# A change to a kernel

A Trainium2 kernel in raw Bass. Each change is traced through the code before it is run; then its result is given, and at the end why.

## The inputs

From the reference program:

~~~python
kernel_name = 'mk_flamingo_gated_d2_seqx_r4_350b77'
~~~

The reference program's inputs, by name, type and shape:

~~~text
x: float32 [8, 112, 256]
ctx_1024: float32 [8, 375, 256]
g_xattn: float32 [2]
g_ffn: float32 [2]
L0_xattn_gamma_x: float32 [256]
L0_xattn_beta_x: float32 [256]
L0_xattn_gamma_l: float32 [256]
L0_xattn_beta_l: float32 [256]
L0_xattn_Wq: float32 [256, 512]
L0_xattn_Wkv: float32 [256, 1024]
L0_xattn_Wo: float32 [512, 256]
L0_ffn_gate_w: float32 [256, 8]
L0_ffn_bias: float32 [8]
L0_ffn_up_w: float32 [8, 256, 1024]
L0_ffn_up_b: float32 [8, 1024]
L0_ffn_down_w: float32 [8, 1024, 256]
L0_ffn_down_b: float32 [8, 256]
L0_ffn_sw_up: float32 [256, 1024]
L0_ffn_sb_up: float32 [1024]
L0_ffn_sw_down: float32 [1024, 256]
L0_ffn_sb_down: float32 [256]
L1_xattn_Wq: float32 [256, 256]
L1_xattn_bq: float32 [256]
L1_xattn_Wk: float32 [256, 256]
L1_xattn_bk: float32 [256]
L1_xattn_Wv: float32 [256, 256]
L1_xattn_bv: float32 [256]
L1_xattn_Wo: float32 [256, 256]
L1_xattn_bo: float32 [256]
L1_ffn_sim_matrix: float32 [256, 16]
L1_ffn_gates: float32 [16]
L1_ffn_q_proj: float32 [16, 256, 64]
L1_ffn_k_proj: float32 [16, 256, 64]
L1_ffn_v_proj: float32 [16, 256, 64]
L1_ffn_o_proj: float32 [16, 64, 256]
~~~

## The kernel

This version passes the check below. Parts that the changes do not touch are left out, as marked.

~~~python
from contextlib import ExitStack
import numpy as np
import concourse.bass as bass
from concourse import mybir
F32 = mybir.dt.float32
F32R = mybir.dt.float32r
ALU = mybir.AluOpType
ACT = mybir.ActivationFunctionType
AX = mybir.AxisListType.X
P = 128
B, TQ, D = 8, 112, 256
TK = 375
TOK = B * TQ
KC = D // P
CR = TK // 3
# ... lines 16 to 20 left out
FM = FF // P
SLOT = P
NTILE = (2 * TOK - E0) // SLOT + E0
H1, DH1 = 16, 16
E1, DH2 = 16, 64
EPS = 1e-5
def positive(v):
    return not isinstance(v, int) or v > 0
def hold(eng, waits_seen):
    eng.sem_inc(waits_seen, 1)
def build(nc, a, out, xs, ys):
    ctx = ExitStack()
    with ctx:
        def sb(name, shape, dt=F32):
            return ctx.enter_context(nc.sbuf_tensor(name, shape, dt))
        def sem(name):
            return ctx.enter_context(nc.semaphore(name))
        ps = ctx.enter_context(nc.psum_tensor("ps", [P, 8, 512], F32))
# ... lines 39 to 46 left out
        mhalf = sb("mhalf", [P, 32])
        phalf = sb("phalf", [P, 32])
        x = sb("x", [TQ, B, D])
        xn = sb("xn", [TQ, B, D])
        xnT = sb("xnT", [P, KC, TOK])
        OT = sb("OT", [P, 4, TOK])
        gate = sb("gate", [P, 4])
        tgate = sb("tgate", [P, 4])
        affine = sb("affine", [P, 4, KC])
        st6 = sb("st6", [TQ, B, 6])
        mv = sb("mv", [TQ, B, 2])
        veps = sb("veps", [TQ, B])
        rstd = sb("rstd", [TQ, B])
# ... lines 60 to 62 left out
        wbuf0 = sb("wbuf0", [P, 2 * FM * D])
        acc = sb("acc", [TQ, B, D])
        rt = sb("rt", [TQ, 11, B * E0])
        rs1 = sb("rs1", [TQ, 8, B])
# ... lines 67 to 73 left out
        before = sb("before", [TQ, TQ])
# ... lines 75 to 82 left out
        sloti = sb("sloti", [TQ, 2 * B], mybir.dt.int32)
        own = sb("own", [1, NTILE, E0])
        ownf = sb("ownf", [1, 2 * NTILE])
        owni = sb("owni", [1, 2 * NTILE], mybir.dt.int32)
# ... lines 87 to 94 stand in the diff
        gates = sb("gates", [P, E1])
        sgate = sb("sgate", [P, E1])
        rw = sb("rw", [TQ, B, E1])
        st6c = sb("st6c", [CR, 3, 6])
        mvc = sb("mvc", [CR, 3, 2])
        vepsc = sb("vepsc", [CR, 3])
        rstdc = sb("rstdc", [CR, 3])
# ... lines 102 to 105 left out
        ARENA = 27648
        arena = sb("arena", [P, ARENA])
        def layout(start, *shapes):
            views, at = [], start
            for shape in shapes:
                n = int(np.prod(shape[1:]))
                names = " ".join("abcd"[:len(shape) - 1])
                v = arena[0:shape[0], at:at + n].rearrange(
                    f"p ({names}) -> p {names}", **dict(zip("abcd", shape[1:])))
                views.append(v)
                at += n
            assert at <= ARENA, at
            return views
        (wq, wkv, wo, cx_0, cx_1, hat_0, hat_1, kvin_0, kvin_1, kaug_0, kaug_1, v_0, v_1, qa_0, qa_1, probs, pT,
         ) = layout(0, [P, KC, H0, P], [P, KC, 1024], [P, 4, D], [CR, 3, D], [CR, 3, D],
                    [CR, 3, D], [CR, 3, D], [P, KC, NKP0], [P, KC, NKP0], [P, H0, NKP0], [P, H0, NKP0],
# ... lines 122 to 134 stand in the diff
        xb = (xb_0, xb_1)
        (wd, wu_0, wu_1, wu_2, wdc_0, wdc_1) = layout(
            0, [P, E0, FM * D], [P, KC, FF], [P, KC, FF], [P, KC, FF], [P, FM, D], [P, FM, D])
# ... lines 138 to 144 stand in the diff
        xg = flat[:, 2048:2816].rearrange("p (k n) -> p k n", k=3)
        xgT = flat[:, 2816:3328].rearrange("p (k c n) -> p k c n", k=2, c=KC)
        s_const, s_x, s_w0, s_small, s_w1, s_wF = (sem(n) for n in (
            "consts_loaded", "x_loaded", "w_l0_loaded", "small_loaded", "w_l1_loaded", "w_l1ffn_loaded"))
        s_cx = [sem("ctx_loaded_even"), sem("ctx_loaded_odd")]
        s_fill = sem("constants_made")
        s_seen = sem("waits_seen")
        s_tanh = sem("gates_tanh")
        s_stat, s_rstd, s_xn = sem("stats_done"), sem("rstd_done"), sem("xn_done")
        s_xt, s_xte = sem("xn_transposed"), sem("xnT_ready")
        s_op = sem("outproj_done")
        s_cst, s_cstat, s_crstd, s_hat, s_lat = (sem(n) for n in (
            "ctx_partial_stats", "ctx_stats", "ctx_rstd", "ctx_normed", "latents_in"))
        s_link_v, s_link_p, s_link_a = sem("vector_chain"), sem("pool_chain"), sem("scalar_chain")
        def ring(tag):
            return {n: sem(f"{tag}_{n}") for n in (
                "t1", "q", "k", "v", "t1e", "qe", "ke", "ve", "s", "max", "exp", "rinv",
                "norm", "pt", "pte", "pv", "ote")}
        L0, L1 = ring("l0"), ring("l1")
        s_qt = sem("l1_q_biased")
        s_rlog = sem("router_logits")
        s_rexp, s_rz = sem("router_exp"), sem("router_z")
        s_route = sem("router_weights")
        s_shw, s_wd = sem("shared_w_loaded"), sem("down_w_loaded")
        s_wu = [sem(f"up_w_loaded_{k}") for k in range(3)]
        s_up, s_gelu, s_down, s_acc = (sem(n) for n in ("sh_up", "sh_gelu", "sh_down", "sh_acc"))
        s_zero, s_mask, s_rank, s_idx, s_own = (sem(n) for n in (
            "slots_cleared", "chosen_mask", "ranks_counted", "slots_known", "tile_owner_known"))
        s_scat = sem("rows_scattered")
        s_xg = [sem(f"slot_rows_loaded_{k}") for k in range(3)]
        s_xgt, s_xgte = sem("slot_rows_transposed"), sem("slot_rowsT_ready")
# ... lines 176 to 181 stand in the diff
            "squares_ready", "gating_products", "gating_norms", "gating_z", "gating_exp", "gating_ready"))
        s_gsum = sem("gating_sums")
        s_sge, s_sgz = sem("gates_exp"), sem("gates_loaded")
        (s_xb, s_m, s_mx, s_qkv, s_qk, s_qkTe, s_sc, s_scm, s_nm, s_ex, s_ri, s_p2, s_p2e, s_o, s_att, s_mixd, s_mt,
         s_mte) = (sem("f_" + n) for n in (
             "xb", "qkv_products", "mix_step", "qkv_ready", "qk_transposed", "qkT_ready", "scores", "masked", "max",
             "exp", "rinv", "p_transposed", "pT_ready", "o", "att", "mixed", "mix_transposed", "mixT_ready"))
        s_mixg = sem("f_group_used")
        s_out, s_y = sem("out_stored"), sem("y_ready")
        block = ctx.enter_context(nc.Block())
        @block.sync
        def _(sp):
            def ctx_load(n, dst, p):
                sp.dma_start(dst[p], a["ctx"][n, :, :].rearrange("(p t) d -> p t d", t=3)).then_inc(s_cx[p], 16)
            sp.dma_start(x[:, :, :], a["x"].rearrange("b q d -> q b d")).then_inc(s_x, 16)
            ctx_load(0, cx, 0)
            sp.dma_start(ident[:, :], a["ident"]).then_inc(s_const, 16)
            sp.dma_start(affine[:, :, :].rearrange("p a c -> p (a c)"), a["affine"]).then_inc(s_const, 16)
            sp.dma_start(qsign[:, :], a["qsign"]).then_inc(s_const, 16)
            sp.dma_start(wq, a["wq"].rearrange("(c p) h m -> p c h m", p=P)).then_inc(s_w0, 16)
            sp.dma_start(cos_t[:, :], a["cos"]).then_inc(s_const, 16)
            sp.dma_start(sin_t[:, :], a["sin"]).then_inc(s_const, 16)
            sp.dma_start(wkv, a["wkv"].rearrange("(c p) n -> p c n", p=P)).then_inc(s_w0, 16)
            ctx_load(1, cx, 1)
            sp.dma_start(wo, a["wo"].rearrange("(c p) n -> p c n", p=P)).then_inc(s_w0, 16)
            small = [
                (gate[:, :], a["gate"].rearrange("(a n) -> a n", a=1).broadcast_to([P, 4])),
                (headmask[:, :], a["headmask"]), (iota[:, :], a["iota"]), (causal[:, :], a["causal"]),
                (gw[:, :, :], a["gate_w"].rearrange("(c p) e -> p c e", p=P)),
                (gbias[:, :], a["rbias"].rearrange("(a n) -> a n", a=1).broadcast_to([P, E0])),
                (upb[:, :], a["upb"]), (before[:, :], a["before"]), (lower[:, :], a["lower"]), (edges[:, :], a["edges"]),
                (firsts[:, :], a["firsts"]),
# ... lines 214 to 220 stand in the diff
            ]
            for dst, src in small:
                sp.dma_start(dst, src).then_inc(s_small, 16)
            assert len(small) == N_SMALL
            sp.dma_start(sw_u, a["sw_up"].rearrange("(c p) n -> p c n", p=P)).then_inc(s_shw, 16)
            sp.dma_start(sw_d, a["sw_down"].rearrange("(m p) n -> p m n", p=P)).then_inc(s_shw, 16)
            for k, name in enumerate(("w1q", "w1k", "w1v", "w1o")):
                sp.dma_start(w1[:, k], a[name].rearrange("(c p) n -> p c n", p=P)).then_inc(s_w1, 16)
            with sp.Fori(0, 3) as i:
                for p in (0, 1):
                    sp.wait_ge(s_hat, i * 2 + p + 1)
                    ctx_load(i * 2 + p + 2, cx, p)
            sp.wait_ge(s_fill, N_FILL)
# ... lines 234 to 236 left out
            sp.wait_ge(s_op, B)
# ... lines 238 to 240 left out
            def e_up_load(i):
                if i >= 3:
                    sp.wait_ge(s_eup, 2 * (i - 3) + 2)
# ... lines 244 to 246 left out
            def e_rows_load(i):
                if i >= 3:
                    sp.wait_ge(s_xgt, i - 2)
                sp.dma_start(xg[:, i % 3, :], xs[i * SLOT:(i + 1) * SLOT, :]).then_inc(s_xg[i % 3], 16)
            sp.wait_ge(s_own, 1)
            e_up_load(0)
            e_up_load(1)
            sp.wait_ge(s_scat, 16 * 2 * B)
            e_rows_load(0)
            e_rows_load(1)
            for i in range(NTILE):
# ... lines 258 to 277 stand in the diff
            sp.wait_ge(s_out, 16 * B)
        @block.gpsimd
        def _(pool):
            pool.memset(ones[:, :], 1.0).then_inc(s_fill, 1)
            pool.memset(mhalf[:, :], -0.5).then_inc(s_fill, 1)
            pool.memset(phalf[:, :], 0.5).then_inc(s_fill, 1)
            pool.memset(kvin_0[:, :, NK0:NKP0], 0.0).then_inc(s_fill, 1)
            pool.memset(kvin_1[:, :, NK0:NKP0], 0.0).then_inc(s_fill, 1)
            pool.memset(probs[:, :, NK0:NKP0], 0.0).then_inc(s_fill, 1)
            pool.memset(wtok[:, :, E0:E0 + 1], 1.0).then_inc(s_fill, 1)
            pool.memset(acc[:, :, :], 0.0).then_inc(s_fill, 1)
            pool.wait_ge(s_fill, N_FILL)
            chain = [0]
            def link(ins):
                chain[0] += 1
                ins.then_inc(s_link_p, 1)
                pool.wait_ge(s_link_p, chain[0])
            def tile_rstd(k):
                pool.wait_ge(s_stat, k + 1)
                link(pool.tensor_scalar(veps[:, :], mv[:, :, 1], EPS, None, ALU.add))
                pool.tensor_tensor(rstd[:, :], veps[:, :], mhalf[0:TQ, 0:B], ALU.pow).then_inc(s_rstd, 1)
            def ctx_norm(n, p, late=False):
                pool.wait_ge(s_cstat, n + 1)
                hold(pool, s_seen)
                pool.tensor_scalar(vepsc[:, :], mvc[:, :, 1], EPS, None, ALU.add).then_inc(s_crstd, 1)
                pool.wait_ge(s_crstd, 2 * n + 1)
                pool.tensor_tensor(rstdc[:, :], vepsc[:, :], mhalf[0:CR, 0:3], ALU.pow).then_inc(s_crstd, 1)
# ... lines 305 to 312 left out
            def latents(n, p):
                if positive(n - 1):
                    pool.wait_ge(L0["v"], (n - 1) * 4)
                pool.tensor_copy(kvin[p][:, :, TK:NK0], xnT[:, :, bass.ds(n * TQ, TQ)]).then_inc(s_lat, 1)
# ... lines 317 to 319 left out
            pool.wait_ge(s_xte, B)
# ... lines 321 to 330 left out
            for k in range(2):
                for b in range(B):
                    pool.indirect_dma_start(
                        out=xs, out_offset=bass.IndirectOffsetOnAxis(ap=sloti[:, k * B + b:k * B + b + 1], axis=0),
                        in_=xn[:, b, :], in_offset=None).then_inc(s_scat, 16)
            pool.wait_ge(s_own, 1)
            for i in range(NTILE):
                if i >= 3:
                    pool.wait_ge(s_egelu, (i - 2) * FM)
                e8 = pool.value_load(owni[0:1, NTILE + i:NTILE + i + 1], min_val=0, max_val=(E0 - 1) * FM)
# ... lines 341 to 357 stand in the diff
                if positive(n - 1):
                    pool.wait_ge(s_m, (n - 1) * 8)
                pool.tensor_copy(xb[p], xnT[:, :, bass.ds(n * TQ, TQ)]).then_inc(s_xb, 1)
            f_rows(0, 0)
            f_rows(1, 1)
            with pool.Fori(0, 3) as i:
# ... lines 364 to 366 left out
        def _(act):
            def xnT_out(k, scale, bias):
                for t in range(B):
                    act.wait_ge(s_xt, k * B + t + 1)
                    for c in range(KC):
                        src = ps[:, t, c * TQ:(c + 1) * TQ]
                        dst = xnT[:, c, t * TQ:(t + 1) * TQ]
                        if scale is None:
                            ins = act.activation(dst, src, ACT.Copy)
                        else:
                            ins = act.activation(dst, src, ACT.Identity, scale=affine[:, scale, c:c + 1],
                                                 bias=affine[:, bias, c:c + 1])
                    ins.then_inc(s_xte, 1)
            act.wait_ge(s_const, 16 * N_CONST)
            def l0_t1(n, p):
                for c in range(KC):
                    act.wait_ge(L0["t1"], n * KC + c + 1)
# ... lines 384 to 387 left out
            def l0_q(n, p):
                for k in range(2):
# ... lines 390 to 392 left out
                    bank = (7, 5)[k]
# ... lines 394 to 442 left out
            act.activation(sgate[:, :], gates[:, :], ACT.Exp, scale=-1.0).then_inc(s_sge, 1)
            xnT_out(1, None, None)
            def sh_gelu(u):
                half, m = u // FM, u % FM
                act.wait_ge(s_up, u + 1)
                if u >= 4:
                    act.wait_ge(s_down, u - 3)
                act.activation(hs[:, u % 4, :], ps[:, u % 2, 0:4 * TQ], ACT.Gelu, bias=upb[:, m:m + 1]).then_inc(s_gelu, 1)
# ... lines 451 to 455 left out
            act.activation(wT[:, 0:4 * TQ], ps[0:E0 + 1, 7, 0:4 * TQ], ACT.Copy).then_inc(s_wte, 1)
            for u in range(FM, 2 * FM):
                sh_gelu(u)
                if u == FM + 2:
                    act.wait_ge(s_wt, 2)
                    act.activation(wT[:, 4 * TQ:], ps[0:E0 + 1, 7, 0:4 * TQ], ACT.Copy).then_inc(s_wte, 1)
            act.wait_ge(s_down, 2 * FM)
            for i in range(NTILE):
                act.wait_ge(s_bt, i + 1)
                if i >= 2:
                    act.wait_ge(s_edown, i - 1)
                for m in range(FM):
                    if m % 4 == 0:
# ... lines 469 to 488 stand in the diff
                if positive(g - 3):
                    act.wait_ge(L1["pt"], g - 3)
                act.activation(probs1[:, h % 4, :], ps[0:TQ, h % 2, 0:TK], ACT.Exp, bias=negmax[0:TQ, h % 2:h % 2 + 1],
                               accum_out=rsum[0:TQ, h % 4:h % 4 + 1]).then_inc(L1["exp"], 1)
            def l1_pt(g, h):
                act.wait_ge(L1["pt"], g + 1)
                if positive(g - 1):
                    act.wait_ge(L1["pv"], g - 1)
# ... lines 497 to 522 stand in the diff
            xnT_out(3, None, None)
            act.wait_ge(s_xte, 4 * B)
            act.activation(xsq, xnT[:, :, :], ACT.Square).then_inc(s_gsq, 1)
# ... lines 526 to 528 left out
            def f_att(n, p, step):
# ... lines 530 to 533 left out
                if step == 2:
                    act.wait_ge(s_nm, n + 1)
                    act.activation(pr2, scm, ACT.Exp, bias=am[:, 0:1], accum_out=am[:, 1:2]).then_inc(s_ex, 1)
                if step == 4:
                    act.wait_ge(s_p2, n + 1)
                    act.activation(pT2, ps[0:TQ, 6, 0:TQ], ACT.Copy).then_inc(s_p2e, 1)
# ... lines 540 to 548 left out
        def _(dve):
            chain = [0]
            def link(ins):
                chain[0] += 1
                ins.then_inc(s_link_v, 1)
                dve.wait_ge(s_link_v, chain[0])
# ... lines 555 to 566 left out
            def tile_stats(src):
                for t in range(B):
                    ins = dve.bn_stats(st6[:, t, :], src[:, t, :])
                link(ins)
                for t in range(B):
                    ins = dve.bn_aggr(mv[:, t, :], st6[:, t, :])
                ins.then_inc(s_stat, 1)
            def tile_norm(k, src, last=True):
                dve.wait_ge(s_rstd, k + 1)
                dve.wait_ge(s_stat, k + 1)
                for t in range(B):
                    ins = dve.tensor_scalar(xn[:, t, :], src[:, t, :], mv[:, t, 0:1], rstd[:, t:t + 1],
                                            ALU.subtract, ALU.mult)
                    if last:
                        ins.then_inc(s_xn, 1)
                if not last:
                    link(ins)
            def residual(k, g, bias):
                dve.wait_ge(s_tanh, 1)
                for t in range(B):
                    dve.wait_ge(s_op, k * B + t + 1)
                    src = ps[0:TQ, t, 0:D]
                    if bias is not None:
                        link(dve.tensor_tensor(xn[:, t, :], src, bias[0:TQ, :], ALU.add))
                        src = xn[:, t, :]
# ... lines 592 to 602 left out
            def l0_k(n, p, m):
# ... lines 604 to 606 left out
                bank = L0_BANK["k", m]
                for half in (0, 1):
                    src = ps[64 * half:64 * half + 64, bank, 0:NK0]
# ... lines 610 to 641 left out
            def bc(v, n):
                return v.unsqueeze(2).broadcast_to([v.shape[0], v.shape[1], n])
# ... lines 644 to 695 left out
            def sh_take(half):
                dve.wait_ge(s_down, (half + 1) * FM)
# ... lines 698 to 701 left out
            def e_rows(i):
                dve.wait_ge(s_xgt, i + 1)
                if i >= 2:
                    dve.wait_ge(s_eup, 2 * (i - 2) + 2)
                dve.tensor_copy(xgT[:, i % 2, :, :].rearrange("p c n -> p (c n)"), ps[:, 6 + i % 2, 0:KC * SLOT])\
                   .then_inc(s_xgte, 1)
            def e_down_w(i):
                if i >= 2:
                    dve.wait_ge(s_edown, i - 1)
                e = dve.value_load(owni[0:1, i:i + 1], min_val=0, max_val=E0 - 1)
                dve.tensor_copy(wdc[i % 2].rearrange("p m n -> p (m n)"),
                                wd[:, bass.ds(e, 1), :].rearrange("p a n -> p (a n)")).then_inc(s_wdc, 1)
            def e_take(i):
                dve.wait_ge(s_edown, i + 1)
                if i >= 2:
                    dve.wait_ge(s_yst[i % 2], 16 * (i // 2))
                dve.tensor_copy(yo[:, i % 2, :], ps[:, 4 + i % 2, 0:D]).then_inc(s_ye, 1)
            sh_take(0)
            dve.wait_ge(s_own, 1)
            dve.wait_ge(s_wd, 16 * E0)
# ... lines 722 to 754 stand in the diff
                    if c == 0 and positive(n - 1):
# ... lines 756 to 789 stand in the diff
            tile_norm(4, x)
            dve.wait_ge(s_gmm, 1)
            link(dve.tensor_copy(n2[:, 0:B], ps[0:TQ, 1, 0:B]))
            dve.tensor_copy(n2[:, B:], ps[0:TQ, 2, 0:E1]).then_inc(s_gsum, 1)
            dve.wait_ge(s_sge, 1)
            link(dve.tensor_scalar(sgate[:, :], sgate[:, :], 1.0, None, ALU.add))
            link(dve.reciprocal(gates[:, :], sgate[:, :]))
            dve.wait_ge(s_gpow, 1)
            link(dve.tensor_scalar(n2[:, :], rn2[:, :], 1e-12, None, ALU.max))
            link(dve.reciprocal(rn2[:, :], n2[:, :]))
# ... lines 800 to 816 left out
            dve.tensor_tensor(gv(1), gv(11), bc(gs[:, 5, :], E1), ALU.subtract).then_inc(s_gz, 1)
# ... lines 818 to 824 left out
            def f_mix(n, p, g):
# ... lines 826 to 828 left out
                for o, m in ((0, mix0), (1, mix1)):
                    src = ps[0:TQ, g % 4, o * 192:o * 192 + 192]
# ... lines 831 to 877 left out
        def _(pe):
            def T(dst, src, k):
                return pe.transpose(dst, src, ident[0:k, 0:k])
            def xn_T(k, j):
                for t in range(B):
                    pe.wait_ge(s_xn, j * B + t + 1)
                    for c in range(KC):
                        ins = T(ps[:, t, c * TQ:(c + 1) * TQ], xn[:, t, c * P:(c + 1) * P], TQ)
                    ins.then_inc(s_xt, 1)
# ... lines 887 to 898 left out
            def l0_q(n, p):
                pe.wait_ge(s_lat, n + 1)
                for k in range(2):
                    bank = L0_BANK["q", k]
# ... lines 903 to 908 left out
            def l0_kv(n, p, j):
                pe.wait_ge(L0["t1e"], (n + 1) * KC)
                for kind in ("k", "v"):
                    l0_bank_free(n, kind, j)
                    bank = L0_BANK[kind, j]
# ... lines 914 to 1008 left out
            def sh_down(u):
# ... lines 1010 to 1013 left out
                for t in range(4):
                    dst = ps[0:TQ, 2 + 2 * half + t // 2, (t % 2) * D:(t % 2) * D + D]
                    ins = pe.matmul(dst, hs[:, u % 4, t * TQ:(t + 1) * TQ], sw_d[:, m, :],
                                    start=(m == 0 and t % 2 == 0), stop=False, skip_group_check=True)
                    if m == FM - 1:
                        g = 4 * half + t
                        ins = pe.matmul(dst, wT[:, g * TQ:(g + 1) * TQ], dnb[:, :], start=False, stop=True,
                                        skip_group_check=True)
# ... lines 1022 to 1050 left out
            def e_rows(i):
                pe.wait_ge(s_xg[i % 3], 16 * (i // 3 + 1))
                if i >= 2:
                    pe.wait_ge(s_xgte, i - 1)
                for c in range(KC):
                    ins = T(ps[:, 6 + i % 2, c * SLOT:(c + 1) * SLOT], xg[:, i % 3, c * P:(c + 1) * P], SLOT)
                ins.then_inc(s_xgt, 1)
            def e_up(i):
                pe.wait_ge(s_wu[i % 3], 16 * (i // 3 + 1))
                pe.wait_ge(s_xgte, i + 1)
                for m in range(FM):
# ... lines 1062 to 1067 left out
                    if m % 4 == 3:
                        ins.then_inc(s_eup, 1)
            def e_down(i):
# ... lines 1071 to 1073 left out
                for m in range(FM):
                    pe.wait_ge(s_egelu, i * FM + m + 1)
                    ins = pe.matmul(ps[:, 4 + i % 2, 0:D], he[:, i % 2, m, :], wdc[i % 2][:, m, :], start=(m == 0),
                                    stop=(m == FM - 1))
                ins.then_inc(s_edown, 1)
            pe.wait_ge(s_idx, 1)
            pe.wait_ge(s_wte, 2)
            pe.wait_ge(s_gelu, 2 * FM)
            pe.wait_ge(s_acc, 4)
            e_rows(0)
            for i in range(NTILE):
                if i + 1 < NTILE:
                    e_rows(i + 1)
                e_up(i)
                if i:
                    e_down(i - 1)
            e_down(NTILE - 1)
# ... lines 1091 to 1143 stand in the diff
                if positive(g - 1):
                    pe.wait_ge(L1["pte"], g - 1)
                for j in range(3):
                    ins = T(ps[0:CR, 2 + h % 2, j * TQ:(j + 1) * TQ], probs1[:, h % 4, j * CR:(j + 1) * CR], TQ)
                ins.then_inc(L1["pt"], 1)
# ... lines 1149 to 1156 stand in the diff
                for j in range(3):
                    ins = pe.matmul(ps[r:r + 32, 4, col:col + TQ], vm[p][:, j, h, :], pT1[:, h % 2, j * TQ:(j + 1) * TQ],
                                    start=(j == 0 and h % 2 == 0), stop=(j == 2 and h % 2 == 1), tile_position=(0, r))
                ins.then_inc(L1["pv"], 1)
# ... lines 1161 to 1192 stand in the diff
            l1_pt(8 * H1 - 1, 15)
            l1_pv(8 * H1 - 1, 15, 7, 1)
            pe.wait_ge(L1["ote"], B)
            out_proj(w1[:, 3], OT, KC)
            xn_T(3, 3)
            pe.wait_ge(s_xte, 4 * B)
# ... lines 1199 to 1209 left out
            pe.wait_ge(s_wF, 32)
# ... lines 1211 to 1222 left out
            def f_att(n, p, step):
# ... lines 1224 to 1233 left out
                if step == 4:
                    pe.wait_ge(s_ex, n + 1)
                    T(ps[0:TQ, 6, 0:TQ], pr2, TQ).then_inc(s_p2, 1)
                if step == 5:
                    pe.wait_ge(s_p2e, n + 1)
                    pe.matmul(ps[0:TQ, 7, 0:DH2], pT2, qkv[:, p, 128:192], start=True, stop=True).then_inc(s_o, 1)
# ... lines 1240 to 1256 left out
            for g in range(8):
                f_att(7, 1, g)
            pe.wait_ge(s_mte, B)
# ... lines 1260 to 1266 stand in the diff
L0_PREV = {job: (L0_ORDER[j - 3][0] + "e", L0_ORDER[j - 3][1] + 1, int(j < 3)) for j, job in enumerate(L0_ORDER)}
L0_PER = {"t1e": 2, "qe": 2, "ke": 4, "ve": 4}
def constants():
    c = {"ident": np.eye(P, dtype=np.float32)}
    inv = (1.0 / np.float32(10000.0) ** (np.arange(0, DH0, 2, dtype=np.float32) / np.float32(DH0))).astype(np.float32)
    pos = (3 * np.arange(CR)[None, :] + np.arange(3)[:, None]).reshape(-1).astype(np.float32)
# ... lines 1273 to 1286 left out
def kernel(**inputs):
# ... lines 1288 to 1290 left out
    def chunks(v):
        return v.reshape(KC, P).T
    wq = i["L0_xattn_Wq"].reshape(D, H0, DH0)
    arrays = {
        "x": i["x"], "ctx": i["ctx_1024"], "gate": np.concatenate([i["g_xattn"], i["g_ffn"]]),
        "wq": np.concatenate([wq, wq[:, :, 32:], wq[:, :, :32]], axis=2),
        "wkv": i["L0_xattn_Wkv"], "wo": i["L0_xattn_Wo"],
        "affine": np.concatenate([chunks(i["L0_xattn_" + n]) for n in ("gamma_x", "beta_x", "gamma_l", "beta_l")], 1),
        "gate_w": i["L0_ffn_gate_w"], "rbias": i["L0_ffn_bias"], "up_w": i["L0_ffn_up_w"],
        "down_w": i["L0_ffn_down_w"], "down_b": i["L0_ffn_down_b"], "sw_up": i["L0_ffn_sw_up"],
# ... lines 1301 to 1308 stand in the diff
    arrays.update(constants())
    arrays = {k: np.ascontiguousarray(v) for k, v in arrays.items()}
    nc = bacc.Bacc("TRN2", target_bir_lowering=False, num_devices=1)
    aps = {k: nc.dram_tensor("in_" + k, v.shape, mybir.dt.from_np(v.dtype), kind="ExternalInput").ap()
           for k, v in arrays.items()}
    out = nc.dram_tensor("out", (B, TQ, D), F32, kind="ExternalOutput").ap()
# ... lines 1315 to 1319 left out
~~~

## The check

Each version is built for the chip and then run in the instruction-level simulator with its race detector on. The run must end, and the outputs must be finite and agree with the reference within bounds. A version can fail by a data race, a semaphore race, a deadlock, NaN or inf, wrong values, a read of memory that it has not written, or a refusal by the build. The simulator fills memory that was never written with NaN and refuses most reads of bytes that still belong to an earlier tile.

## Change 1, to the kernel above

~~~diff
--- before.py
+++ after.py
@@ -87,8 +87,7 @@
         bt = sb("bt", [P, 3, FM])
         yo = sb("yo", [SLOT, 2, D])
         w1 = sb("w1", [P, 4, KC, D])
-        b1 = sb("b1", [P, 2, KC])
-        bv = sb("bv", [P, D])
+        b1 = sb("b1", [P, 3, KC])
         bo = sb("bo", [P, D])
         simm = sb("simm", [P, KC, E1])
         simsq = sb("simsq", [P, KC, E1])
@@ -122,13 +121,15 @@
                     [KP0, 4, 512], [KP0, 4, 512], [P, H0, TQ], [P, H0, TQ], [TQ, 4, NKP0], [KP0, 4, 4 * TQ])
         cx, hat, kvin, kaug = (cx_0, cx_1), (hat_0, hat_1), (kvin_0, kvin_1), (kaug_0, kaug_1)
         v0, qaug = (v_0, v_1), (qa_0, qa_1)
-        (cy_0, cy_1, ctxT_0, ctxT_1, kT_0, kT_1, vm_0, vm_1, qt, qm_0, qm_1, probs1, pT1,
-         ) = layout(0, [CR, 3, D], [CR, 3, D], [P, KC, TK], [P, KC, TK], [P, KC, TK], [P, KC, TK],
-                    [CR, 3, H1, 32], [CR, 3, H1, 32], [P, KC, TQ], [P, H1, TQ], [P, H1, TQ],
-                    [TQ, 4, TK], [CR, 2, 3 * TQ])
-        cy, ctxT, kT = (cy_0, cy_1), (ctxT_0, ctxT_1), (kT_0, kT_1)
+        (kT, vc, vm_0, vm_1, qt, qm_0, qm_1, probs1, pT1,
+         ) = layout(0, [P, B, KC, TK], [CR, B, 3, D], [CR, 3, H1, 32], [CR, 3, H1, 32], [P, KC, TQ], [P, H1, TQ],
+                    [P, H1, TQ], [TQ, 4, TK], [CR, 2, 3 * TQ])
         vm, qm = (vm_0, vm_1), (qm_0, qm_1)
-        (wqkv, wo1) = layout(ARENA - 6144 - 2048, [P, KC, E1, 3 * DH2], [P, E1 * DH2 // P, D])
+        NEAR = 5
+        near = wbuf0[:, 0:NEAR * KC * TK].rearrange("p (b c k) -> p b c k", b=NEAR, c=KC)
+        (far,) = layout(19024, [P, B - NEAR, KC, TK])
+        (wqkv,) = layout(ARENA - 6144, [P, KC, E1, 3 * DH2])
+        wo1 = wbuf0[:, 0:2048].rearrange("p (k n) -> p k n", k=E1 * DH2 // P)
         (mixT, xsq, xb_0, xb_1, qkv, mix0, mix1, qkT, scm, pr2, pT2, att, mixed, g1,
          ) = layout(0, [P, 8, TOK], [P, KC, TOK], [P, KC, TQ], [P, KC, TQ], [TQ, 2, 192], [TQ, 192], [TQ, 192],
                     [DH2, 2, TQ], [TQ, TQ], [TQ, TQ], [TQ, TQ], [TQ, DH2], [TQ, E1, DH2], [TQ, 16, B * E1])
@@ -138,7 +139,7 @@
         wu, wdc = (wu_0, wu_1, wu_2), (wdc_0, wdc_1)
         sw_u = wbuf0[:, 0:FM * D].rearrange("p (c n) -> p c n", c=KC)
         sw_d = wbuf0[:, FM * D:2 * FM * D].rearrange("p (m n) -> p m n", m=FM)
-        got = wbuf0[0:TQ, :].rearrange("p (k n) -> p k n", k=2 * B)
+        (got,) = layout(ARENA - 6144, [TQ, 2 * B, D])
         flat = OT[:, :, :].rearrange("p c q -> p (c q)")
         hs = flat[:, 0:16 * TQ].rearrange("p (k n) -> p k n", k=4)
         he = flat[:, 0:2048].rearrange("p (k m n) -> p k m n", k=2, m=FM)
@@ -176,6 +177,9 @@
         s_bt, s_wdc = sem("tile_bias_ready"), sem("tile_down_w_ready")
         s_eup, s_egelu, s_edown, s_ye = (sem(n) for n in ("e_up", "e_gelu", "e_down", "e_y_ready"))
         s_yst = [sem("y_stored_even"), sem("y_stored_odd")]
+        s_mstat, s_mrstd, s_mnorm = sem("moe_pair_stats"), sem("moe_pair_rstd"), sem("rows_combined")
+        s_near, s_far, s_kv, s_kve, s_vm = (sem(n) for n in (
+            "ctxT_near_loaded", "ctxT_far_loaded", "kv_products", "kv_ready", "values_spread"))
         s_got = [sem(f"y_gathered_{b}") for b in range(B)]
         s_wt, s_wte = sem("wT_done"), sem("wT_ready")
         s_gsq, s_gmm, s_gpow, s_gz, s_gexp, s_grw = (sem(n) for n in (
@@ -214,7 +218,6 @@
                 (dnb[0:E0, :], a["down_b"]),
                 (dnb[E0:E0 + 1, :], a["sb_down"].rearrange("(a n) -> a n", a=1)),
                 (b1[:, :, :].rearrange("p a c -> p (a c)"), a["bqk"]),
-                (bv[:, :], a["bv"].rearrange("(a n) -> a n", a=1).broadcast_to([P, D])),
                 (bo[:, :], a["bo"].rearrange("(a n) -> a n", a=1).broadcast_to([P, D])),
                 (simm[:, :, :], a["sim"].rearrange("(c p) e -> p c e", p=P)),
                 (gates[:, :], a["gates"].rearrange("(a n) -> a n", a=1).broadcast_to([P, E1])),
@@ -258,20 +261,22 @@
                 if i + 2 < NTILE:
                     e_up_load(i + 2)
                     e_rows_load(i + 2)
+                if 3 <= i < 3 + NEAR:
+                    if i == 3:
+                        sp.wait_ge(s_down, 2 * FM)
+                    sp.dma_start(near[:, i - 3], a["ctxT"][i - 3, :, :].rearrange("(c p) k -> p c k", p=P))\
+                      .then_inc(s_near, 16)
                 if i:
                     sp.wait_ge(s_ye, i)
                     sp.dma_start(ys[(i - 1) * SLOT:i * SLOT, :], yo[:, (i - 1) % 2, :]).then_inc(s_yst[(i - 1) % 2], 16)
             sp.wait_ge(s_ye, NTILE)
             sp.dma_start(ys[(NTILE - 1) * SLOT:, :], yo[:, (NTILE - 1) % 2, :]).then_inc(s_yst[(NTILE - 1) % 2], 16)
-            sp.wait_ge(s_edown, NTILE)
-            ctx_load(0, cy, 0)
-            ctx_load(1, cy, 1)
+            sp.wait_ge(s_eup, 2 * NTILE)
+            sp.dma_start(far, a["ctxT"][NEAR:, :, :].rearrange("b (c p) k -> p b c k", p=P)).then_inc(s_far, 16)
+            sp.wait_ge(s_kve, 4 * NEAR)
+            sp.dma_start(wo1, a["o_proj"].rearrange("(k p) n -> p k n", p=P)).then_inc(s_wF, 16)
+            sp.wait_ge(s_mnorm, B)
             sp.dma_start(wqkv, a["wqkv"].rearrange("(c p) e n -> p c e n", p=P)).then_inc(s_wF, 16)
-            sp.dma_start(wo1, a["o_proj"].rearrange("(k p) n -> p k n", p=P)).then_inc(s_wF, 16)
-            with sp.Fori(0, 3) as i:
-                for p in (0, 1):
-                    sp.wait_ge(L1["t1"], (i * 2 + p + 1) * KC)
-                    ctx_load(i * 2 + p + 2, cy, p)
             for t in range(B):
                 sp.wait_ge(s_y, t + 1)
                 sp.dma_start(out[t, :, :], x[:, t, :]).then_inc(s_out, 16)
@@ -341,17 +346,39 @@
                 pool.tensor_copy(bt[:, i % 3, :], upb[:, bass.ds(e8 + FM, FM)]).then_inc(s_bt, 1)
             pool.wait_ge(s_yst[0], 16 * ((NTILE + 1) // 2))
             pool.wait_ge(s_yst[1], 16 * (NTILE // 2))
-            pool.wait_ge(s_down, 2 * FM)
+            def pair_rstd(k):
+                pool.wait_ge(s_mstat, k + 1)
+                link(pool.tensor_scalar(veps[:, 2 * k:2 * k + 2], mv[:, 2 * k:2 * k + 2, 1], EPS, None, ALU.add))
+                pool.tensor_tensor(rstd[:, 2 * k:2 * k + 2], veps[:, 2 * k:2 * k + 2], mhalf[0:TQ, 0:2], ALU.pow)\
+                    .then_inc(s_mrstd, 1)
+            pool.wait_ge(s_edown, NTILE)
             for b in range(B):
                 for k in range(2):
                     pool.indirect_dma_start(
                         out=got[:, 2 * b + k, :], out_offset=None, in_=ys,
                         in_offset=bass.IndirectOffsetOnAxis(ap=sloti[:, k * B + b:k * B + b + 1], axis=0))\
                         .then_inc(s_got[b], 16)
+                if b in (4, 6):
+                    pair_rstd(b // 2 - 2)
+            pool.memset(vm_0[:, :, :, :], 0.0).then_inc(s_fill, 1)
+            pair_rstd(2)
+            pool.memset(vm_1[:, :, :, :], 0.0).then_inc(s_fill, 1)
+            pair_rstd(3)
+            def spread(n):
+                pool.wait_ge(s_kve, 4 * n + 4)
+                if n == 0:
+                    pool.wait_ge(s_fill, N_FILL + 2)
+                if n >= 2:
+                    pool.wait_ge(L1["pv"], (n - 1) * H1)
+                src = vc[:, n].rearrange("p j (g o d) -> p j g o d", o=2, d=DH1)
+                dst = vm[n % 2].rearrange("p j (g o) d -> p j g o d", o=2)
+                for j in range(3):
+                    for o in (0, 1):
+                        ins = pool.tensor_copy(dst[:, j, :, o, 16 * o:16 * o + 16], src[:, j, :, o, :])
+                ins.then_inc(s_vm, 1)
+            for n in range(B):
+                spread(n)
             tile_rstd(3)
-            pool.memset(vm_0[:, :, :, :], 0.0).then_inc(s_fill, 1)
-            pool.memset(vm_1[:, :, :, :], 0.0).then_inc(s_fill, 1)
-            tile_rstd(4)
             pool.wait_ge(s_gsum, 1)
             pool.tensor_tensor(rn2[:, :], n2[:, :], phalf[0:TQ, 0:B + E1], ALU.pow).then_inc(s_gpow, 1)
             def f_rows(n, p):
@@ -469,20 +496,22 @@
                         act.wait_ge(s_eup, 2 * i + m // 4 + 1)
                     act.activation(he[:, i % 2, m, :], ps[:, 2 * (i % 2) + m // 4, (m % 4) * SLOT:(m % 4 + 1) * SLOT],
                                    ACT.Gelu, bias=bt[:, i % 3, m:m + 1]).then_inc(s_egelu, 1)
-            xnT_out(2, None, None)
-            def l1_t1(n, p):
-                for c in range(KC):
-                    act.wait_ge(L1["t1"], n * KC + c + 1)
-                    if c == 0 and positive(n - 1):
-                        act.wait_ge(L1["v"], (n - 1) * 3)
-                    act.activation(ctxT[p][:, c, :], ps[:, 5 + c, 0:TK], ACT.Copy).then_inc(L1["t1e"], 1)
-            def l1_k(n, p):
-                for c in range(KC):
-                    act.wait_ge(L1["k"], n * KC + c + 1)
-                    if c == 0 and positive(n - 1):
-                        act.wait_ge(L1["s"], (n - 1) * H1)
-                    act.activation(kT[p][:, c, :], ps[:, (6, 7)[c], 0:TK], ACT.Identity,
-                                   bias=b1[:, 1, c:c + 1]).then_inc(L1["ke"], 1)
+            def kv_out(n):
+                for k in range(KC):
+                    act.wait_ge(s_kv, 4 * n + k + 1)
+                    act.activation(kT[:, n, k, :], ps[:, k, 0:TK], ACT.Identity, bias=b1[:, 1, k:k + 1]).then_inc(s_kve, 1)
+                act.wait_ge(s_kv, 4 * n + 3)
+                act.activation(vc[:, n, 0:2, :].rearrange("p j d -> p (j d)"), ps[0:CR, 2, :], ACT.Copy).then_inc(s_kve, 1)
+                act.wait_ge(s_kv, 4 * n + 4)
+                act.activation(vc[:, n, 2, :], ps[0:CR, 3, 0:D], ACT.Copy).then_inc(s_kve, 1)
+            def rowsT_out(t):
+                act.wait_ge(s_xt, 2 * B + t + 1)
+                act.activation(xnT[:, :, t * TQ:(t + 1) * TQ], ps[:, 4 + t % 2, 0:KC * TQ].rearrange("p (c q) -> p c q", c=KC),
+                               ACT.Copy).then_inc(s_xte, 1)
+            for n in range(B):
+                kv_out(n)
+                for t in L1_ROWS[n]:
+                    rowsT_out(t)
             def l1_exp(n, h):
                 g = n * H1 + h
                 act.wait_ge(L1["max"], g + 1)
@@ -497,26 +526,19 @@
                 act.activation(pT1[:, h % 2, :], ps[0:CR, 2 + h % 2, 0:3 * TQ], ACT.Copy).then_inc(L1["pte"], 1)
             def l1_ot(n):
                 act.wait_ge(L1["pv"], (n + 1) * H1)
-                act.activation(OT[:, 0:KC, bass.ds(n * TQ, TQ)], ps[:, 4, 0:KC * TQ].rearrange("p (c q) -> p c q", c=KC),
-                               ACT.Copy).then_inc(L1["ote"], 1)
-            def l1_batch(n, p, nxt):
+                for c in range(KC):
+                    ins = act.activation(OT[:, c, n * TQ:(n + 1) * TQ], ps[:, 4, c * TQ:(c + 1) * TQ], ACT.Identity,
+                                         bias=b1[:, 2, c:c + 1])
+                ins.then_inc(L1["ote"], 1)
+            def l1_batch(n):
                 for h in range(H1):
                     l1_exp(n, h)
-                    if nxt and h == 2:
-                        l1_t1(n + 1, 1 - p)
-                    if nxt and h == 6:
-                        l1_k(n + 1, 1 - p)
-                    if h >= 2 or positive(n):
+                    if h >= 2 or n:
                         l1_pt(n * H1 + h - 2, (h - 2) % 16)
-                    if h == 2 and positive(n):
+                    if h == 2 and n:
                         l1_ot(n - 1)
-            l1_t1(0, 0)
-            l1_k(0, 0)
-            l1_batch(0, 0, True)
-            with act.Fori(0, 3) as i:
-                l1_batch(i * 2 + 1, 1, True)
-                l1_batch(i * 2 + 2, 0, True)
-            l1_batch(7, 1, False)
+            for n in range(B):
+                l1_batch(n)
             l1_pt(8 * H1 - 2, 14)
             l1_pt(8 * H1 - 1, 15)
             l1_ot(7)
@@ -722,33 +744,47 @@
             e_down_w(0)
             e_down_w(1)
             sh_take(1)
+            e_rows(0)
             for i in range(NTILE):
-                e_rows(i)
+                if i + 1 < NTILE:
+                    e_rows(i + 1)
                 if i:
                     e_take(i - 1)
                     if i + 1 < NTILE:
                         e_down_w(i + 1)
             e_take(NTILE - 1)
             dve.wait_ge(s_acc, 4)
+            def rows_norm(t):
+                dve.wait_ge(s_mrstd, t // 2 + 1)
+                dve.tensor_scalar(xn[:, t, :], x[:, t, :], mv[:, t, 0:1], rstd[:, t:t + 1], ALU.subtract, ALU.mult)\
+                   .then_inc(s_xn, 1)
             for b in range(B):
                 dve.wait_ge(s_got[b], 32)
                 for k in range(2):
                     link(dve.scalar_tensor_tensor(acc[:, b, :], got[:, 2 * b + k, :], wtop[:, k, b:b + 1], acc[:, b, :],
                                                   ALU.mult, ALU.add))
-            link(dve.tensor_scalar(acc[:, :, :], acc[:, :, :], 0.1, None, ALU.mult))
-            link(dve.tensor_reduce(rs1[:, 0, :], acc[:, :, :], AX, ALU.max, apply_absolute_value=True))
-            link(dve.tensor_scalar(rs1[:, 1, :], rs1[:, 0, :], 1e-6, None, ALU.add))
-            link(dve.reciprocal(rs1[:, 2, :], rs1[:, 1, :]))
-            link(dve.tensor_tensor(acc[:, :, :], acc[:, :, :], bc(rs1[:, 2, :], D), ALU.mult))
-            link(dve.scalar_tensor_tensor(x[:, :, :], acc[:, :, :], tgate[0:TQ, 2:3], x[:, :, :], ALU.mult, ALU.add))
-            tile_stats(x)
-            tile_norm(3, x)
+                link(dve.tensor_reduce(rs1[:, 0, b:b + 1], acc[:, b, :], AX, ALU.max, apply_absolute_value=True))
+                link(dve.tensor_scalar(rs1[:, 1, b:b + 1], rs1[:, 0, b:b + 1], 0.1, 1e-6, ALU.mult, ALU.add))
+                link(dve.reciprocal(rs1[:, 2, b:b + 1], rs1[:, 1, b:b + 1]))
+                link(dve.tensor_scalar(rs1[:, 3, b:b + 1], rs1[:, 2, b:b + 1], 0.1, tgate[0:TQ, 2:3], ALU.mult, ALU.mult))
+                ins = dve.scalar_tensor_tensor(x[:, b, :], acc[:, b, :], rs1[:, 3, b:b + 1], x[:, b, :], ALU.mult, ALU.add)
+                ins.then_inc(s_mnorm, 1)
+                dve.wait_ge(s_mnorm, b + 1)
+                link(dve.bn_stats(st6[:, b, :], x[:, b, :]))
+                ins = dve.bn_aggr(mv[:, b, :], st6[:, b, :])
+                if b % 2:
+                    ins.then_inc(s_mstat, 1)
+                if b >= 3 and b % 2:
+                    rows_norm(b - 3)
+                    rows_norm(b - 2)
+            rows_norm(6)
+            rows_norm(7)
             def l1_q(n, p):
                 for c in range(KC):
                     dve.wait_ge(L1["q"], n * KC + c + 1)
                     if positive(n):
                         dve.wait_ge(L1["qe"], n * KC)
-                    dve.tensor_scalar(qt[:, c, :], ps[:, (7, 5)[c], 0:TQ], b1[:, 0, c:c + 1], 0.25,
+                    dve.tensor_scalar(qt[:, c, :], ps[:, 6 + c, 0:TQ], b1[:, 0, c:c + 1], 0.25,
                                       ALU.add, ALU.mult).then_inc(s_qt, 1)
                 for c in range(KC):
                     dve.wait_ge(s_qt, n * KC + c + 1)
@@ -756,34 +792,16 @@
                         dve.wait_ge(L1["s"], (n - 1) * H1)
                     dve.tensor_tensor(qm[p][:, 8 * c:8 * c + 8, :], bcm(qt[:, c, :], 8), bc(headmask[:, :], TQ),
                                       ALU.mult).then_inc(L1["qe"], 1)
-            def l1_v(n, p, j):
-                dve.wait_ge(L1["v"], n * 3 + j + 1)
-                if j == 0 and positive(n - 1):
-                    dve.wait_ge(L1["pv"], (n - 1) * H1)
-                src = ps[0:CR, (5, 6, 7)[j], 0:D].rearrange("p (g o d) -> p g o d", o=2, d=DH1)
-                bias = bv[0:CR, :].rearrange("p (g o d) -> p g o d", o=2, d=DH1)
-                dst = vm[p][:, j].rearrange("p (g o) d -> p g o d", o=2)
-                for o in (0, 1):
-                    ins = dve.tensor_tensor(dst[:, :, o, 16 * o:16 * o + 16], src[:, :, o, :], bias[:, :, o, :], ALU.add)
-                ins.then_inc(L1["ve"], 1)
             def l1_batch(n, p, nxt):
                 for h in range(H1):
                     softmax_max(L1, n * H1 + h, h, TK)
                     if nxt and h == 4:
                         l1_q(n + 1, 1 - p)
-                    if nxt and h in (8, 10, 12):
-                        l1_v(n + 1, 1 - p, (h - 8) // 2)
-                    if h >= 1 or positive(n):
+                    if h >= 1 or n:
                         softmax_norm(L1, n * H1 + h - 1, (h - 1) % 16, probs1, TK)
-            dve.wait_ge(s_fill, N_FILL + 2)
             l1_q(0, 0)
-            for j in range(3):
-                l1_v(0, 0, j)
-            l1_batch(0, 0, True)
-            with dve.Fori(0, 3) as i:
-                l1_batch(i * 2 + 1, 1, True)
-                l1_batch(i * 2 + 2, 0, True)
-            l1_batch(7, 1, False)
+            for n in range(B):
+                l1_batch(n, n % 2, n + 1 < B)
             softmax_norm(L1, 8 * H1 - 1, 15, probs1, TK)
             residual(1, 1, bo)
             tile_stats(x)
@@ -1091,53 +1109,60 @@
             pe.wait_ge(s_egelu, NTILE * FM)
             pe.wait_ge(s_ye, NTILE)
             pe.wait_ge(s_xgte, NTILE)
-            xn_T(2, 2)
+            def kv(n):
+                src = near[:, n] if n < NEAR else far[:, n - NEAR]
+                if n == 0:
+                    pe.wait_ge(s_near, 16 * NEAR)
+                if n == NEAR:
+                    pe.wait_ge(s_far, 16)
+                for k in range(KC):
+                    if n:
+                        pe.wait_ge(s_kve, 4 * n - 3 + k)
+                    for c in range(KC):
+                        ins = pe.matmul(ps[:, k, 0:TK], w1[:, 1, c, k * P:(k + 1) * P], src[:, c, :],
+                                        start=(c == 0), stop=(c == KC - 1))
+                    ins.then_inc(s_kv, 1)
+                for j in range(3):
+                    if n and j != 1:
+                        pe.wait_ge(s_kve, 4 * n - 1 + j // 2)
+                    for c in range(KC):
+                        ins = pe.matmul(ps[0:CR, 2 + j // 2, (j % 2) * D:(j % 2) * D + D], src[:, c, j * CR:(j + 1) * CR],
+                                        w1[:, 2, c, :], start=(c == 0 and j != 1), stop=(c == KC - 1),
+                                        skip_group_check=True)
+                    if j:
+                        ins.then_inc(s_kv, 1)
+            def rows_T(t):
+                pe.wait_ge(s_xn, 2 * B + t + 1)
+                if t >= 2:
+                    pe.wait_ge(s_xte, 2 * B + t - 1)
+                for c in range(KC):
+                    ins = T(ps[:, 4 + t % 2, c * TQ:(c + 1) * TQ], xn[:, t, c * P:(c + 1) * P], TQ)
+                ins.then_inc(s_xt, 1)
+            def l1_q(n):
+                pe.wait_ge(s_xte, 2 * B + n + 1)
+                for k in range(KC):
+                    if n:
+                        pe.wait_ge(s_qt, (n - 1) * KC + k + 1)
+                    for c in range(KC):
+                        ins = pe.matmul(ps[:, 6 + k, 0:TQ], w1[:, 0, c, k * P:(k + 1) * P],
+                                        xnT[:, c, n * TQ:(n + 1) * TQ], start=(c == 0), stop=(c == KC - 1))
+                    ins.then_inc(L1["q"], 1)
+            pe.wait_ge(s_w1, 64)
+            for n in range(B):
+                kv(n)
+                for t in L1_ROWS[n]:
+                    rows_T(t)
+                if n == B - 2:
+                    l1_q(0)
+            pe.wait_ge(s_kve, 4 * B)
             pe.wait_ge(s_xte, 3 * B)
-            def l1_t1(n, p):
-                pe.wait_ge(s_cx[p], (n // 2 + 5) * 16 if isinstance(n, int) else n * 8 + (8 if p else 16) + 64)
-                if positive(n):
-                    pe.wait_ge(L1["ve"], n * 3)
-                for c in range(KC):
-                    for t in range(3):
-                        ins = T(ps[:, 5 + c, t * CR:(t + 1) * CR], cy[p][:, t, c * P:(c + 1) * P], CR)
-                    ins.then_inc(L1["t1"], 1)
-            def l1_q(n, p):
-                for k in range(KC):
-                    bank = (7, 5)[k]
-                    if k == 0:
-                        if positive(n):
-                            pe.wait_ge(L1["ve"], n * 3)
-                    else:
-                        pe.wait_ge(L1["t1e"], n * KC + 1)
-                    for c in range(KC):
-                        ins = pe.matmul(ps[:, bank, 0:TQ], w1[:, 0, c, k * P:(k + 1) * P],
-                                        xnT[:, c, bass.ds(n * TQ, TQ)], start=(c == 0), stop=(c == KC - 1))
-                    ins.then_inc(L1["q"], 1)
-            def l1_k(n, p):
-                pe.wait_ge(L1["t1e"], (n + 1) * KC)
-                pe.wait_ge(s_qt, n * KC + 1)
-                for k in range(KC):
-                    for c in range(KC):
-                        ins = pe.matmul(ps[:, (6, 7)[k], 0:TK], w1[:, 1, c, k * P:(k + 1) * P], ctxT[p][:, c, :],
-                                        start=(c == 0), stop=(c == KC - 1))
-                    ins.then_inc(L1["k"], 1)
-            def l1_v(n, p, j):
-                if j == 0:
-                    pe.wait_ge(s_qt, (n + 1) * KC)
-                else:
-                    pe.wait_ge(L1["ke"], n * KC + j)
-                for c in range(KC):
-                    ins = pe.matmul(ps[0:CR, (5, 6, 7)[j], 0:D], ctxT[p][:, c, j * CR:(j + 1) * CR], w1[:, 2, c, :],
-                                    start=(c == 0), stop=(c == KC - 1))
-                ins.then_inc(L1["v"], 1)
             def l1_s(n, p, h):
                 g = n * H1 + h
                 if h == 0:
                     pe.wait_ge(L1["qe"], (n + 1) * KC)
-                    pe.wait_ge(L1["ke"], (n + 1) * KC)
                 if positive(g - 1):
                     pe.wait_ge(L1["exp"], g - 1)
-                pe.matmul(ps[0:TQ, h % 2, 0:TK], qm[p][:, h, :], kT[p][:, h // 8, :], start=True, stop=True)\
+                pe.matmul(ps[0:TQ, h % 2, 0:TK], qm[p][:, h, :], kT[:, n, h // 8, :], start=True, stop=True)\
                   .then_inc(L1["s"], 1)
             def l1_pt(g, h):
                 pe.wait_ge(L1["norm"], g + 1)
@@ -1149,8 +1174,8 @@
             def l1_pv(g, h, n, p):
                 pe.wait_ge(L1["pte"], g + 1)
                 if h == 0:
-                    pe.wait_ge(L1["ve"], (n + 1) * 3)
-                    if positive(n):
+                    pe.wait_ge(s_vm, n + 1)
+                    if n:
                         pe.wait_ge(L1["ote"], n)
                 pair = h // 2
                 r, col = 32 * (pair % 4), (pair // 4) * TQ
@@ -1161,32 +1186,16 @@
             def l1_batch(n, p, nxt):
                 for h in range(H1):
                     l1_s(n, p, h)
-                    if nxt:
-                        if h == 2:
-                            l1_t1(n + 1, 1 - p)
-                        if h == 4:
-                            l1_q(n + 1, 1 - p)
-                        if h == 6:
-                            l1_k(n + 1, 1 - p)
-                        if h in (8, 10, 12):
-                            l1_v(n + 1, 1 - p, (h - 8) // 2)
-                    if h >= 2 or positive(n):
+                    if nxt and h == 4:
+                        l1_q(n + 1)
+                    if h >= 2 or n:
                         l1_pt(n * H1 + h - 2, (h - 2) % 16)
                     if h >= 3:
                         l1_pv(n * H1 + h - 3, h - 3, n, p)
-                    elif positive(n):
+                    elif n:
                         l1_pv(n * H1 + h - 3, h + 13, n - 1, 1 - p)
-            pe.wait_ge(s_w1, 64)
-            l1_t1(0, 0)
-            l1_q(0, 0)
-            l1_k(0, 0)
-            for j in range(3):
-                l1_v(0, 0, j)
-            l1_batch(0, 0, True)
-            with pe.Fori(0, 3) as i:
-                l1_batch(i * 2 + 1, 1, True)
-                l1_batch(i * 2 + 2, 0, True)
-            l1_batch(7, 1, False)
+            for n in range(B):
+                l1_batch(n, n % 2, n + 1 < B)
             l1_pv(8 * H1 - 3, 13, 7, 1)
             l1_pt(8 * H1 - 2, 14)
             l1_pv(8 * H1 - 2, 14, 7, 1)
@@ -1260,7 +1269,8 @@
             pe.wait_ge(s_mx, 64)
             pe.wait_ge(s_att, B)
             out_proj(wo1, mixT, 8)
-N_CONST, N_W0, N_SMALL, N_FILL = 5, 3, 18, 8
+N_CONST, N_W0, N_SMALL, N_FILL = 5, 3, 17, 8
+L1_ROWS = ((), (), (0,), (1, 2), (3, 4), (5, 6), (7,), ())
 L0_ORDER = [("t1", 0), ("t1", 1), ("q", 0), ("q", 1), ("k", 0), ("v", 0), ("k", 1), ("v", 1), ("k", 2), ("v", 2),
             ("k", 3), ("v", 3)]
 L0_BANK = {job: 5 + j % 3 for j, job in enumerate(L0_ORDER)}
@@ -1301,8 +1311,8 @@
         "upb": np.concatenate([i["L0_ffn_sb_up"], i["L0_ffn_up_b"].reshape(-1)]).reshape((E0 + 1) * FM, P).T,
         "sw_down": i["L0_ffn_sw_down"], "sb_down": i["L0_ffn_sb_down"],
         "w1q": i["L1_xattn_Wq"].T, "w1k": i["L1_xattn_Wk"].T, "w1v": i["L1_xattn_Wv"].T, "w1o": i["L1_xattn_Wo"].T,
-        "bqk": np.concatenate([chunks(i["L1_xattn_bq"]), chunks(i["L1_xattn_bk"])], 1),
-        "bv": i["L1_xattn_bv"], "bo": i["L1_xattn_bo"], "sim": i["L1_ffn_sim_matrix"], "gates": i["L1_ffn_gates"],
+        "bqk": np.concatenate([chunks(i["L1_xattn_" + n]) for n in ("bq", "bk", "bv")], 1),
+        "ctxT": i["ctx_1024"].transpose(0, 2, 1), "bo": i["L1_xattn_bo"], "sim": i["L1_ffn_sim_matrix"], "gates": i["L1_ffn_gates"],
         "wqkv": np.concatenate([i["L1_ffn_q_proj"], i["L1_ffn_k_proj"], i["L1_ffn_v_proj"]], 2).transpose(1, 0, 2),
         "o_proj": i["L1_ffn_o_proj"].reshape(E1 * DH2, D),
     }
~~~

### Trace

1. Hunks in order.
- `b1` grows to `[P, 3, KC]` and `bv` goes.
- The L1 arena layout becomes `kT`, `vc`, `vm`, `qt`, `qm`, `probs1`, `pT1`, with `near` in `wbuf0`, `far` at 19024, `wqkv` at 21504 and `wo1` in `wbuf0`. `got` moves to arena 21504.
- New semaphores: `s_mstat`, `s_mrstd`, `s_mnorm`, `s_near`, `s_far`, `s_kv`, `s_kve`, `s_vm`.
- `small` loses one entry.
- sync: context is loaded as `ctxT`, and the `cy` loads go.
- gpsimd: `pair_rstd`, memsets moved, `spread`, one `tile_rstd` fewer.
- scalar: `kv_out`, `rowsT_out`, bias in `l1_ot`.
- vector: rows combined per batch, one `tile_stats`/`tile_norm` pair removed, `l1_v` removed.
- tensor: `kv`, `rows_T`, a shorter `l1_q`; banks 0-3, 4-5, 6-7.
- Constants and host arrays: `N_SMALL` 17, `bqk` with three parts, `ctxT`.

2. Space. `kT` is 8·2·375 = 6000, `vc` 6144 (to 12144), two `vm` of 1536 (15216), `qt` 224 (15440), two `qm` of 1792 (19024), `probs1` 1500 (20524), `pT1` 672 (21196). `far` covers 19024 to 21274, over `probs1` and `pT1`. Is `far` still read when `probs1` is written? PE has `pe.wait_ge(s_kve, 4 * B)` before the first `l1_s`, and `l1_exp` waits for the max of that score, so all `kv` reads are finished. `got` covers 21504 to 25600 and `wqkv` 21504 to 27648; the `wqkv` load waits for `s_mnorm` 8, after the last linked read of `got`.

3. `near` holds 3750 columns where `sw_u` and `sw_d` (2·FM·D columns) were. At i = 3, `sp.wait_ge(s_down, 2 * FM)` follows the last shared-expert product. `wo1` overwrites 2048 of these columns after `s_kve` 20, that is after `kv(4)` is evacuated. PE waits for all 80 of `s_near`, so a partial count of several DMAs does not pass.

4. `got` and `far` against the expert weights. The gathers wait for `s_edown` NTILE, after the last read of `wdc`; `far` waits for `s_eup` 2·NTILE, after the last read of `wu`. The `vm` memsets lie over former weights and stand behind the same `s_edown` wait.

5. `kv` in PSUM. Bank 2 takes j = 0 in columns 0-255 with start and j = 1 in columns 256-511 without. The Trainium skill's PSUM page says a starting matmul clears the written bits of the whole bank in its quadrants. So j = 1, c = 0 finds clear bits and overwrites, and c = 1 adds. Reuse for n = 1: k = 0 waits for `s_kve` 1, k = 1 for 2, j = 0 for 3, j = 2 for 4; these are exactly the four evacuations of n = 0. For n = 7 the values are 25, 26, 27, 28, matching 4·6+1 to 4·6+4.

6. Rows. `rows_T(2)` waits for `s_xte` 17, the copy of row 0 out of bank 4. `l1_q(0)` runs at n = 6 in banks 6 and 7, free since `s_xgte` NTILE. `l1_pv` uses bank 4 only after `s_xte` 24.

7. Vector tile loop. `e_rows(i + 1)` now precedes `e_take(i - 1)`. At i = 1 it needs `s_xgt` 3 and `s_eup` 2; PE issues `e_up(0)` and then `e_rows(2)` without needing `e_take(0)`, so there is no cycle.

8. Combination loop. At b = 3, `rows_norm(0)` needs `s_mrstd` 1; the pool gives it after issuing gather 4 and seeing `s_mstat` 1 (b = 1). At b = 7, `s_mrstd` 3 needs `s_mstat` 3 (b = 5). Pair 3 follows b = 7 and serves rows 6 and 7. The arithmetic max·0.1 + 1e-6, reciprocal, ·0.1·gate matches the former apart from rounding, in another order. The added `bv` after the products is right because normalized probabilities sum to one.

9. `spread`. At n = 2 it needs `L1["pv"]` 16, all heads of batch 0, which need `s_vm` 1. At n = 7 it needs 96. No cycle here.

10. The removed statistics pass. Which counts remain on `s_stat` and `s_rstd`? Before, after the MoE, `tile_stats(x)` and `tile_norm(3, x)` paired with the pool's `tile_rstd(3)`; after L1, `tile_stats(x)` and `tile_norm(4, x)` paired with `tile_rstd(4)`. `tile_norm(3, x)` waited for `s_rstd` 4, so `tile_rstd(3)` gave the fourth increment and `tile_rstd(4)` the fifth.
Now the MoE pass uses `s_mstat` and `s_mrstd`, the pool keeps only `tile_rstd(3)`, and the post-MoE `tile_stats(x)` is gone. Totals become `s_stat` = 4 and `s_rstd` = 4.

11. Is the reader renumbered? The second vector hunk ends with `tile_stats(x)` at old line 789; the next line, printed outside the diff, is `tile_norm(4, x)`, unchanged. It executes `dve.wait_ge(s_rstd, k + 1)` with k = 4, a wait for 5, and then `dve.wait_ge(s_stat, k + 1)`, also 5. The pool's `tile_rstd(3)` gets its `s_stat` 4, gives the fourth `s_rstd`, and goes on to `pool.wait_ge(s_gsum, 1)`. `s_gsum` comes from the vector engine after `tile_norm`. No printed line supplies a fifth increment; the earlier calls are left out, but the old exact wait fixes their number at three.

12. Consequence: the vector engine stops; `xn_T(3, 3)` on PE waits for `s_xn` 25 with only 24 given; scalar waits in `xnT_out(3, ...)`; sync waits for `s_y`. Nothing else releases them.

13. The forecast is a hang at `tile_norm(4, x)`, certain on every schedule. The places before it (shared arena ranges, bank reuse, per-pair statistics) are each closed by a wait, so no earlier fault is expected.

Verdict before the run: it deadlocks (chance of passing: 4 in 100).

### Result

The version deadlocked.

~~~text
DeadlockException: Deadlock detected!
simulate(): machine quiescent with 52 timeline(s) still parked — deadlock:
  core 0 I-10008: parked on SemWait { wait: SyncWait { sync_type: semaphore, id: 113, ant_name: Some("xn_done"), wait_mode: sem_ge_imm, wait_value: Some(25), wait_reg: None }, receive_overhead_ns: 29 }
  core 0 I-1211:
~~~

## Trying a fix

Steps 10 to 12 found this: the core 0 wait on `xn_done` for 25 is `xn_T(3, 3)`, starved because `tile_norm(4, x)` wants `s_rstd` 5 and `s_stat` 5. The message is cut before the vector engine's wait. The reader needs the index 3 of its remaining producer.

~~~diff
--- before.py
+++ after.py
@@ -806,5 +806,5 @@
             residual(1, 1, bo)
             tile_stats(x)
-            tile_norm(4, x)
+            tile_norm(3, x)
             dve.wait_ge(s_gmm, 1)
             link(dve.tensor_copy(n2[:, 0:B], ps[0:TQ, 1, 0:B]))
~~~

With index 3, both waits ask for 4, which the last `tile_stats(x)` and `tile_rstd(3)` supply. The index serves only these waits, so the arithmetic stays the same, and `s_xn` reaches 32 for `xn_T(3, 3)`. The risk is a fault that the hang hid in the gating or the final attention, where the new places of `wqkv` and `wo1` are first read. Their loads total 32 on `s_wF`, so this risk is small. Chance of passing: 87 in 100.

The patched version passed the check.

The run confirms that counts of 4 end the hang and that outputs pass; no chip ran it. The patch cures the fault: the index matches the series shortened by one pass, and nothing of the change is given up. The forecast's "supply" of 4 rests on earlier passes in left-out lines, which the run supports. No printed line shows another stale index.

## Why change 1 failed

The rule comes from the code: a `wait_ge` count must not exceed the increments that can be given before it. Before the change, the fifth pass of the pool, `tile_rstd(4)`, and the second late `tile_stats(x)` protected `tile_norm(4, x)`. A chip would hang too (not run): the Trainium skill's debugging page lists unsatisfiable semaphore waits as a cause of hangs.

The trace in hindsight. The forecast was right, by the real cause. Step 11 decided it, on the count of step 10. One phrase in step 11 is false: "the old exact wait fixes their number at three". The wait is `wait_ge`, a lower bound, so it proves at least three earlier increments, not exactly three. The earlier calls are in left-out lines, so the totals of 4 in step 10 rest on inference. The stop at `xn_done` 25 and the pass of the patched version support that inference. In step 12, the wait of sync for `s_y` is printed, while the producer of `s_y` is in left-out lines. The patched version also supports the closures of steps 2 to 9 in the simulator.

To carry over. When a change moves one pass of a numbered producer-consumer series to its own semaphores, recount the old semaphores' increments and renumber every later index-derived wait on each engine, including calls just outside the diff.
